# A change to a kernel

A Trainium2 kernel in raw Bass. Each change is traced through the code before it is run; then its result is given, and at the end why.

## The inputs

From the reference program:

~~~python
kernel_name = 'mk_adaln_d1_jaxref_r8_82b141'
~~~

The reference program's inputs, by name, type and shape:

~~~text
L0_attn_hidden_states: float32 [1, 1024, 512]
L0_attn_q_weight: float32 [512, 512]
L0_attn_q_scale: float32 [512]
L0_attn_k_weight: float32 [128, 512]
L0_attn_k_scale: float32 [128]
L0_attn_v_weight: float32 [128, 512]
L0_attn_v_scale: float32 [128]
L0_attn_o_weight: float32 [512, 512]
L0_attn_o_scale: float32 [512]
L0_ffn_gate_w: float32 [16, 512]
L0_ffn_w_gate_up: float32 [16, 256, 512]
L0_ffn_w_down: float32 [16, 512, 128]
L0_ffn_shared_w_gate_up: float32 [1024, 512]
L0_ffn_shared_w_down: float32 [512, 512]
L0_c: float32 [1, 512]
L0_wmod: float32 [512, 3072]
~~~

## The kernel

This version passes the check below. Parts that the changes do not touch are left out, as marked.

~~~python
import concourse.bass as bass
from concourse import mybir
from contextlib import ExitStack
P = 128
S = 1024
D = 512
KC = D // P
TT = S // P
HALF = 512
NH, NKV, DH = 32, 8, 16
G = NH // NKV
# ... lines 12 to 25 stand in the diff
    ALU, ACT, AX = mybir.AluOpType, mybir.ActivationFunctionType, mybir.AxisListType.X
    x_t = x.rearrange("(t p) n -> p t n", p=P)
    out_t = out.rearrange("(t p) n -> p t n", p=P)
    wmod_k = wmod.rearrange("(k p) n -> p k n", p=P)
    ctx = ExitStack()
    with ctx:
        def sb(name, shape, dt=f32):
# ... lines 33 to 39 stand in the diff
        r1 = sb("r1", [P, 12288])
        r2 = sb("r2", [P, TT * D])
        r3 = sb("r3", [P, TT * D])
        rx = sb("rx", [P, TT * D])
        sgu_sb = sb("sgu_sb", [P, KC, 2 * SI])
        r5 = sb("r5", [P, KC * D])
        tmp = sb("tmp", [P, 3, D])
# ... lines 47 to 71 stand in the diff
        sd_sb = r5[:].rearrange("p (k n) -> p k n", k=KC)
        asT = r2[:].rearrange("p (k n) -> p k n", k=KC)
# ... lines 74 to 80 left out
        scol = sb("scol", [P, QK_TILES])
        qk_sc = sb("qk_sc", [P, QK_TILES])
# ... lines 83 to 85 left out
        mcol = sb("mcol", [P, 2, KC])
        stats = sb("stats", [P, TT, 6])
# ... lines 88 to 98 stand in the diff
        both = c_flat[:, 256:400].rearrange("p (t e) -> p t e", e=E)
        cand = rt[:, 0:128].rearrange("p (t e) -> p t e", e=E)
        hot = rt[:, 128:416].rearrange("p (k t e) -> p k t e", k=TOPK, e=E)
        col = sb("col", [P, 6, TT])
        wcol = sb("wcol", [P, TOPK, TT])
        rev = sb("rev", [P, E])
        pos_f = sb("pos_f", [P, TOPK, TT])
# ... lines 106 to 132 stand in the diff
        h2_ready, h2_t, h2T_ready, logits = sem("h2_ready"), sem("h2_t"), sem("h2T_ready"), sem("logits")
        shift_ready, exp_ready, hot_ready, ranks = sem("shift_ready"), sem("exp_ready"), sem("hot_ready"), sem("ranks")
        pos_ready, rows_out, tile_ready = sem("pos_ready"), sem("rows_out"), sem("tile_ready")
        s_gu, s_silu, s_act, s_down, s_added = (sem(n) for n in ("s_gu", "s_silu", "s_act", "s_down", "s_added"))
        xs_in = [sem("xs_in0"), sem("xs_in1")]
        x_tr, xT_ready, gu_mm, sg_ready = sem("x_tr"), sem("xT_ready"), sem("gu_mm"), sem("sg_ready")
        act_ready, act_tr, actT_ready = sem("act_ready"), sem("act_tr"), sem("actT_ready")
        dn_mm, y_ready = sem("dn_mm"), sem("y_ready")
        y_out = [sem("y_out0"), sem("y_out1")]
        got_y = [sem("got_y0"), sem("got_y1")]
# ... lines 143 to 207 stand in the diff
                group(i * 2 + 2, 0)
# ... lines 209 to 220 stand in the diff
            sp.wait_ge(rows_out, 16 * TOPK * TT)
            def load_rows(j, b):
                sp.dma_start(xs[:, b, :], rows_d[bass.ds(j * P, P), :]).then_inc(xs_in[b], 16)
# ... lines 224 to 237 left out
        def _(pool):
# ... lines 239 to 242 left out
            pool.wait_ge(consts, 3)
            nc.gpsimd.affine_select(out=ident[:], in_=ident[:], compare_op=ALU.not_equal, fill=1.0, base=0,
                                    pattern=[[-1, P]], channel_multiplier=1).then_inc(consts, 1)
            nc.gpsimd.affine_select(out=before[:], in_=before[:], compare_op=ALU.is_gt, fill=0.0, base=0,
# ... lines 247 to 278 stand in the diff
                for k in range(TOPK):
                    nc.gpsimd.indirect_dma_start(
# ... lines 281 to 294 left out
        def _(act):
# ... lines 296 to 300 left out
            for h in range(2):
# ... lines 302 to 304 left out
                if h == 0:
                    act.wait_ge(w_in, 16)
                    nc.scalar.activation(absw, signw, ACT.Abs).then_inc(abs_ready, 1)
                    act.wait_ge(abs_ready, 1)
                    nc.scalar.activation(signw, signw, ACT.Sign).then_inc(sign_ready, 1)
            act.wait_ge(wo_in, 16)
# ... lines 311 to 323 stand in the diff
                    for i in range(2):
                        act.wait_ge(scores, g * 32 + (2 * s + i + 1))
# ... lines 326 to 387 left out
        def _(dve):
            linked = [0]
            def link(ins):
                linked[0] += 1
                ins.then_inc(dve_chain, 1)
# ... lines 393 to 410 stand in the diff
                dve.wait_ge(std_ready, h + 1)
                link(V.reciprocal(rstd[:, 4 * h:4 * h + 4], rstd[:, 4 * h:4 * h + 4]))
                for t in range(4 * h, 4 * h + 4):
                    V.tensor_scalar(xn[:, t, :], x_sb[:, t, :], mv[:, t, 0:1], rstd[:, t:t + 1],
                                    ALU.subtract, ALU.mult).then_inc(xn_ready, 1)
# ... lines 416 to 424 stand in the diff
            for n in range(2 * KC):
                half, k = divmod(n, KC)
# ... lines 427 to 456 stand in the diff
                dve.wait_ge(v_ready, half + 1)
            dve.wait_ge(w_sums, 2)
            link(V.tensor_scalar(za, ps[:, 4, :], 1.0 / D, 1e-8, ALU.mult, ALU.max))
            link(V.tensor_tensor(rows[:, 4, :], za, rows[:, 4, :], ALU.mult))
            for j in range(4):
                dve.wait_ge(mod_mm, j + 3)
                src = ps[:, 5 + j % 2, :]
                if j in (0, 3):
# ... lines 465 to 467 left out
                    ins = V.scalar_tensor_tensor(out=rows[:, j, :], in0=z, scalar=1.0, in1=za,
                                                 op0=ALU.subtract, op1=ALU.mult)
                else:
# ... lines 471 to 517 stand in the diff
                V.engine_nop().then_inc(o_mm_read, 1)
                nan_to_num(z, za, zm)
# ... lines 520 to 566 left out
            link(V.tensor_tensor(lg, ps[:, 5, 0:TT * E].rearrange("p (t e) -> p t e", e=E),
                                 cnt[:, 2, :].unsqueeze(1).to_broadcast([P, TT, E]), ALU.add))
            for k in range(TOPK):
# ... lines 570 to 576 stand in the diff
            V.tensor_copy(tile_ei[:], tile_e[:, 1, :]).then_inc(tile_ready, 1)
            for n in range(2 * KC):
# ... lines 579 to 621 left out
        def _(pe):
            T = nc.tensor
            def mm(o, lhsT, rhs, k, n):
                return T.matmul(o, lhsT, rhs, start=(k == 0), stop=(k == n - 1))
# ... lines 626 to 633 stand in the diff
            pe.wait_ge(c_ready, 2)
            for j in range(2):
                pe.wait_ge(wmod_in[j], 16)
                for n in range(KC):
                    for k in range(KC):
                        last = mm(ps[:, 3, KC * j + n:KC * j + n + 1], wmod_ring[:, j, k, n * P:(n + 1) * P],
# ... lines 640 to 642 left out
            for k in range(KC):
                last = mm(ps[:, 4, :], ones[:], absw_o[:, k, :], k, KC)
            last.then_inc(w_sums, 1)
            for n in range(2 * KC):
                half, k = divmod(n, KC)
# ... lines 648 to 676 stand in the diff
                    pe.wait_ge(mod_read, j - 3)
                for k in range(KC):
# ... lines 679 to 708 stand in the diff
                half, kt = divmod(s, TT)
                pe.wait_ge(probs_ready, g * 32 + (2 * s + 2))
                if s == 0:
                    pe.wait_ge(vg_ready, g + 1)
                if kt == 0 and not (first and half == 0):
                    pe.wait_ge(o_read, g * 2 + half)
                for hd in range(G):
                    last = T.matmul(ps[32 * hd:32 * hd + 32, 4, :], vg[:, par, kt, :],
                                    probs[:, (2 * s + hd // 2) % 4, (hd % 2) * HALF:(hd % 2 + 1) * HALF],
# ... lines 718 to 746 stand in the diff
                group(i * 2 + 2, 0)
# ... lines 748 to 755 stand in the diff
                    last = mm(ps[:, t % 2, :], oT[:, m, t * P:(t + 1) * P], signw_o[:, m, :], m, KC)
                last.then_inc(o_mm, 1)
            pe.wait_ge(gate_in, 16)
            for half in range(2):
                pe.wait_ge(h2_ready, 4 * half + 4)
                for k in range(KC):
# ... lines 762 to 764 left out
                    for t in range(4):
                        last = T.transpose(ps[:, 2 + n % 2, t * P:(t + 1) * P],
# ... lines 767 to 864 left out
def kernel(**inputs):
# ... lines 866 to 868 left out
    a = {k.removeprefix("L0_"): np.asarray(v) for k, v in inputs.items()}
    def chunks(w_t):
# ... lines 871 to 881 stand in the diff
        "wgu": a["ffn_w_gate_up"].reshape(E, 2 * I, KC, P).transpose(3, 0, 2, 1).reshape(P, E, KC * 2 * I),
# ... lines 883 to 895 left out
~~~

## The check

Each version is built for the chip and then run in the instruction-level simulator with its race detector on. The run must end, and the outputs must be finite and agree with the reference within bounds. A version can fail by a data race, a semaphore race, a deadlock, NaN or inf, wrong values, a read of memory that it has not written, or a refusal by the build. The simulator fills memory that was never written with NaN and refuses most reads of bytes that still belong to an earlier tile.

## Change 1, to the kernel above

~~~diff
--- before.py
+++ after.py
@@ -12,14 +12,20 @@
 KV = NKV * DH
 QK_TILES = (D + KV) // P
 PARTS = 3
-PAIRS = ((0, 0), (0, 1), (1, 0), (0, 2), (2, 0), (1, 1))
-KROWS = len(PAIRS) * DH
+Q_PARTS_OF = (3, 2, 1)
+KROWS = sum(Q_PARTS_OF) * DH
 AROWS = KROWS + PARTS
 E, I, TOPK = 16, 128, 2
 SI = 512
 TILES = (TOPK * S - E) // P + E
+PARTS_OUT = 32 * QK_TILES
 LN_EPS = 1e-5
 MAX_BANKS = 3
+HALF_UNITS = G * (TT // 2) * 2
+PERIOD = ([("unit", n) for n in (0, 1)] + [("transpose", 1)] + [("unit", n) for n in range(2, HALF_UNITS + 2)]
+          + [("transpose", 0)] + [("unit", n) for n in range(HALF_UNITS + 2, 2 * HALF_UNITS)])
+LEAD = 46
+assert len(PERIOD) % MAX_BANKS == 0
 BIG = 1e6
 def build(nc, x, wqkv, wo, qk_scale, v_scale, o_scale, gate, wgu, wd, sgu, sd, c, wmod, out):
     f32, bf16, i32 = mybir.dt.float32, mybir.dt.bfloat16, mybir.dt.int32
@@ -33,7 +39,10 @@
             return ctx.enter_context(nc.sbuf_tensor(name, shape, dt))
         def sem(name):
             return ctx.enter_context(nc.semaphore(name))
-        q_parts_d = nc.dram_tensor("q_parts_d", [PARTS, D + KV, S], bf16).ap()
+        q_parts_d = nc.dram_tensor("q_parts_d", [NKV, PARTS, DH, G, S], bf16).ap()
+        k_parts_d = nc.dram_tensor("k_parts_d", [PARTS, KV, S], bf16).ap()
+        o_d = nc.dram_tensor("o_d", [NKV, 2, G, 2 * DH, HALF], f32).ap()
+        inv_d = nc.dram_tensor("inv_d", [NKV, 2, G, HALF], f32).ap()
         rows_d = nc.dram_tensor("rows_d", [TILES * P, D], f32).ap()
         moe_d = nc.dram_tensor("moe_d", [TILES * P, D], f32).ap()
         wgu_sb = sb("wgu_sb", [P, E, KC * 2 * I])
@@ -47,25 +56,27 @@
         rows = sb("rows", [P, 5, D])
         c_bc = sb("c_bc", [P, KC, P])
         ident = sb("ident", [P, P])
+        identb = sb("identb", [P, P], bf16)
         before = sb("before", [P, P])
         ones = sb("ones", [P, P])
         x_sb = rx[:].rearrange("p (t n) -> p t n", n=D)
         wmod_ring = r1[:, 0:4096].rearrange("p (b k n) -> p b k n", b=2, k=KC)
-        absw = r1[:, 4096:7168].rearrange("p (k n) -> p k n", k=KC)
-        absw_o = r1[:, 7168:9216].rearrange("p (k n) -> p k n", k=KC)
-        signw = r1[:, 9216:12288].rearrange("p (k n) -> p k n", k=KC)
-        parts_st = r1[:, 4096:5632].bitcast(bf16).rearrange("p (b a n) -> p b a n", b=2, a=PARTS)
+        signw = r1[:, 4096:7168].rearrange("p (k n) -> p k n", k=KC)
+        absw = r1[:, 7168:10240].rearrange("p (k n) -> p k n", k=KC)
+        absw_o = r1[:, 10240:12288].rearrange("p (k n) -> p k n", k=KC)
+        v_sb = r1[:, 10240:12288].rearrange("p (t h n) -> p t h n", t=TT, h=NKV)
+        zq = r1[:, 8704:9728].rearrange("p (b n) -> p b n", b=2)
+        parts_st = r1[:, 7168:8704].bitcast(bf16).rearrange("p (b a n) -> p b a n", b=2, a=PARTS)
         signw_o = r5[:].rearrange("p (k n) -> p k n", k=KC)
         xn = r2[:].rearrange("p (t n) -> p t n", n=D)
         hT = r3[:].rearrange("p (k n) -> p k n", k=KC)
-        q_ring = r1[:, 0:4096].bitcast(bf16).rearrange("p (b h n) -> p b h n", b=2, h=G)
-        k_ring = r1[:, 4096:5120].bitcast(bf16).rearrange("p (b n) -> p b n", b=2)
-        ov = r1[:, 5120:6144].rearrange("p (b n) -> p b n", b=2)
-        vg = r1[:, 6144:6656].rearrange("p (b t n) -> p b t n", b=2, t=TT)
-        v_sb = r1[:, 6656:8704].rearrange("p (t h n) -> p t h n", t=TT, h=NKV)
+        q_ring = r1[:, 0:4096].bitcast(bf16).rearrange("p (b f h n) -> p b f h n", b=2, f=2, h=G)
+        k_all = r1[:, 4096:8192].bitcast(bf16).rearrange("p (h n) -> p h n", h=NKV)
+        ov = r1[:, 8192:9216].rearrange("p (b n) -> p b n", b=2)
+        vg = r1[:, 9216:9728].rearrange("p (b t n) -> p b t n", b=2, t=TT)
         probs = rx[:].rearrange("p (b n) -> p b n", b=4)
         oT = r2[:].rearrange("p (m n) -> p m n", m=KC)
-        den = r3[:].rearrange("p (m n) -> p m n", m=KC)
+        inv = r3[:].rearrange("p (m n) -> p m n", m=KC)
         wd_sb = r1[:, 0:8192].rearrange("p (e n) -> p e n", e=E)
         h2T = r1[:, 8192:12288].rearrange("p (k n) -> p k n", k=KC)
         h2 = r3[:].rearrange("p (t n) -> p t n", n=D)
@@ -88,11 +99,13 @@
         mv = sb("mv", [P, TT, 2])
         rstd = sb("rstd", [P, TT])
         gate_sb = sb("gate_sb", [P, KC, E])
-        mxh = sb("mxh", [P, 2 * G * TT])
-        mxc = sb("mxc", [P, G * TT])
+        mxh = sb("mxh", [P, 2, HALF_UNITS])
         rt = sb("rt", [P, 448])
-        mneg = rt[0:G * TT, 0:2 * P].rearrange("p (a n) -> p a n", n=P)
-        mparts = rt[0:G * TT, 2 * P:2 * P + 192].bitcast(bf16).rearrange("p (a n) -> p a n", n=P)
+        mxc = rt[:, 0:16]
+        mrest = rt[:, 16:48].rearrange("p (a n) -> p a n", a=2)
+        mcols = rt[:, 48:72].bitcast(bf16).rearrange("p (a n) -> p a n", a=PARTS)
+        mparts = rt[0:PARTS * 16, 72:200].bitcast(bf16).rearrange("p (b n) -> p b n", b=2)
+        sums = rt[:, 200:232].rearrange("p (b n) -> p b n", b=2)
         c_flat = c_bc[:].rearrange("p k n -> p (k n)")
         lg = c_flat[:, 0:128].rearrange("p (t e) -> p t e", e=E)
         pr = c_flat[:, 128:256].rearrange("p (t e) -> p t e", e=E)
@@ -106,27 +119,33 @@
         pos = sb("pos", [P, TOPK, TT], i32)
         cnt_i = c_flat[:, 400:432].bitcast(i32).rearrange("p (a e) -> p a e", e=E)
         cnt = sb("cnt", [P, 4, E])
-        tile_no = sb("tile_no", [1, TILES])
+        tile_no = rt[0:1, 416:416 + TILES]
         tile_cmp = tmp[0:1, 2, 0:TILES * E].rearrange("p (j e) -> p j e", e=E)
-        tile_e = mxh[0:1, 0:2 * TILES].rearrange("p (a n) -> p a n", a=2)
+        tile_e = mxh[0:1, :, 0:TILES]
         tile_ei = sb("tile_ei", [1, TILES], i32)
         ps = ctx.enter_context(nc.psum_tensor("ps", [P, 8, HALF], f32))
-        x_in, w_in, wo_in, small_in, c_in = (sem(n) for n in ("x_in", "w_in", "wo_in", "small_in", "c_in"))
+        w_in, wo_in, small_in, c_in = (sem(n) for n in ("w_in", "wo_in", "small_in", "c_in"))
+        x_in = [sem(f"x_in{n}") for n in range(TT // 2)]
         wmod_in = [sem("wmod_in0"), sem("wmod_in1")]
         consts, abs_ready, sign_ready, c_ready = (sem(n) for n in ("consts", "abs_ready", "sign_ready", "c_ready"))
-        w_sums, mod_mm, mod_read = sem("w_sums"), sem("mod_mm"), sem("mod_read")
+        scales_ready, w_sums, mod_mm, mod_read = sem("scales_ready"), sem("w_sums"), sem("mod_mm"), sem("mod_read")
         var_ready, std_ready, xn_ready = sem("var_ready"), sem("std_ready"), sem("xn_ready")
         h_t, hT_ready, qkv_mm, qkv_read = sem("h_t"), sem("hT_ready"), sem("qkv_mm"), sem("qkv_read")
         parts_ready, v_ready, v_ones = sem("parts_ready"), sem("v_ready"), sem("v_ones")
         parts_out = [sem("parts_out0"), sem("parts_out1")]
-        qk_in = [sem("qk_in0"), sem("qk_in1")]
+        k_in = sem("k_in")
+        q_in = [[sem(f"q_in{b}{h}") for h in range(2)] for b in range(2)]
         max_row_in = [sem("max_row_in0"), sem("max_row_in1")]
-        k_ones = sem("k_ones")
-        max_scores, max_read, max_cols = sem("max_scores"), sem("max_read"), sem("max_cols")
-        max_t, max_parts = sem("max_t"), sem("max_parts")
+        k_ones, identb_ready = sem("k_ones"), sem("identb_ready")
+        max_slot, max_read = sem("max_slot"), sem("max_read")
+        max_cols, max_parts = sem("max_cols"), sem("max_parts")
         scores, probs_ready, pv_done = sem("scores"), sem("probs_ready"), sem("pv_done")
         o_read, vg_ready = sem("o_read"), sem("vg_ready")
         o_out = [sem("o_out0"), sem("o_out1")]
+        o_in = [sem("o_in0"), sem("o_in1")]
+        sums_in = [sem("sums_in0"), sem("sums_in1")]
+        inv_out = [sem("inv_out0"), sem("inv_out1")]
+        inv_ready = sem("inv_ready")
         wgu_in, sgu_in, wd_in, sd_in = sem("wgu_in"), sem("sgu_in"), sem("wd_in"), sem("sd_in")
         gate_in, x2_in, zero_ready, zero_out = sem("gate_in"), sem("x2_in"), sem("zero_ready"), sem("zero_out")
         oT_ready, o_mm, o_mm_read = sem("oT_ready"), sem("o_mm"), sem("o_mm_read")
@@ -143,65 +162,107 @@
         out_ready, out_done = sem("out_ready"), sem("out_done")
         dve_chain, act_chain = sem("dve_chain"), sem("act_chain")
         block = ctx.enter_context(nc.Block())
-        def parity(g):
-            return g % 2
+        def slots_before(g, n):
+            if isinstance(g, int) and g == 0:
+                return n - (n > 2)
+            return g * len(PERIOD) + (n - 1)
         @block.sync
         def _(sp):
             sp.dma_start(c_sb[:], c).then_inc(c_in, 16)
             for h in range(2):
-                sp.dma_start(x_sb[:, 4 * h:4 * h + 4, :], x_t[:, 4 * h:4 * h + 4, :]).then_inc(x_in, 16)
+                for t in range(4 * h, 4 * h + 4, 2):
+                    sp.dma_start(x_sb[:, t:t + 2, :], x_t[:, t:t + 2, :]).then_inc(x_in[t // 2], 16)
                 if h == 0:
-                    sp.wait_ge(x_in, 16)
-            sp.dma_start(signw, wqkv).then_inc(w_in, 16)
+                    sp.dma_start(signw, wqkv).then_inc(w_in, 16)
+            for j in range(2):
+                sp.dma_start(wmod_ring[:, j], wmod_k[:, :, j * D:(j + 1) * D]).then_inc(wmod_in[j], 16)
             sp.dma_start(qk_sc[:], qk_scale).then_inc(small_in, 16)
             sp.dma_start(v_sc[:], v_scale.partition_broadcast(P)).then_inc(small_in, 16)
             sp.dma_start(rows[:, 4, :], o_scale.partition_broadcast(P)).then_inc(small_in, 16)
+            sp.dma_start(signw_o, wo).then_inc(wo_in, 16)
             sp.dma_start(gate_sb[:], gate).then_inc(gate_in, 16)
-            for j in range(4):
-                if j >= 2:
-                    sp.wait_ge(mod_mm, j - 1)
+            for j in range(2, 4):
+                sp.wait_ge(mod_mm, j - 1)
                 sp.dma_start(wmod_ring[:, j % 2], wmod_k[:, :, j * D:(j + 1) * D]).then_inc(wmod_in[j % 2], 16)
-                if j == 1:
-                    sp.dma_start(signw_o, wo).then_inc(wo_in, 16)
             for n in range(2 * QK_TILES):
-                half, m = divmod(n, QK_TILES)
+                m, half = divmod(n, 2)
+                cols = slice(half * HALF, (half + 1) * HALF)
                 sp.wait_ge(parts_ready, n + 1)
-                sp.dma_start(q_parts_d[:, m * P:(m + 1) * P, half * HALF:(half + 1) * HALF].rearrange("a p n -> p a n"),
-                             parts_st[:, n % 2]).then_inc(parts_out[n % 2], 16)
+                for b in range(2):
+                    r = slice(b * G * DH, (b + 1) * G * DH)
+                    dst = (k_parts_d[:, r, cols].rearrange("a p n -> p a n") if m == 0 else
+                           q_parts_d[2 * (m - 1) + b, :, :, :, cols].rearrange("a d h n -> (d h) a n"))
+                    sp.dma_start(dst, parts_st[r, n % 2]).then_inc(parts_out[n % 2], 16)
             for b in range(2):
-                sp.wait_ge(parts_out[b], 16 * QK_TILES)
-            def load_group(g, par):
-                for n, (a, b) in enumerate(PAIRS):
-                    q = q_parts_d[a, bass.ds(g * (G * DH), G * DH), :].rearrange("(h d) n -> d h n", d=DH)
-                    sp.dma_start(q_ring[DH * n:DH * n + DH, par], q).then_inc(qk_in[par], 16)
-                    sp.dma_start(k_ring[DH * n:DH * n + DH, par], q_parts_d[b, bass.ds(g * DH + D, DH), :])\
-                        .then_inc(qk_in[par], 16)
-            def load_max(g, par):
-                sp.wait_ge(max_parts, g + 1)
-                for a in range(PARTS):
-                    sp.dma_start(q_ring[KROWS + a:KROWS + a + 1, par], mparts[:, a, :]).then_inc(max_row_in[par], 16)
-            def store_o(g, par, half):
+                sp.wait_ge(parts_out[b], PARTS_OUT)
+            def load_q(g, par, half):
+                cols = slice(half * HALF, (half + 1) * HALF)
+                row = 0
+                for n in Q_PARTS_OF:
+                    sp.dma_start(q_ring[row:row + n * DH, par, half],
+                                 q_parts_d[bass.ds(g, 1), 0:n, :, :, cols].rearrange("g a d h n -> (g a d) h n"))\
+                        .then_inc(q_in[par][half], 16)
+                    row += n * DH
+            def load_max(g, par, half):
+                sp.wait_ge(max_parts, g * 2 + half + 1)
+                sp.dma_start(q_ring[KROWS:AROWS, par, half].rearrange("p h n -> p (h n)"), mparts[:, half, :])\
+                    .then_inc(max_row_in[half], 16)
+            def store_o(g, half):
                 sp.wait_ge(o_read, g * 2 + half + 1)
-                m = g // 2 if isinstance(g, int) else (g - par) // 2
-                for hd in range(G):
-                    row = par * G * DH + hd * DH
-                    for src, dst in ((32 * hd, oT), (32 * hd + DH, den)):
-                        sp.dma_start(dst[row:row + DH, bass.ds(m, 1), half * HALF:(half + 1) * HALF]
-                                     .rearrange("p a n -> p (a n)"),
-                                     ov[src:src + DH, half, :]).then_inc(o_out[half], 16)
+                sp.dma_start(o_d[bass.ds(g, 1), half].rearrange("g h r n -> (g h r) n"), ov[:, half, :])\
+                    .then_inc(o_out[half], 16)
+            def chunk_of(g, par):
+                return g // 2 if isinstance(g, int) else (g - par) // 2
+            def load_o(g, par, half):
+                sp.wait_ge(o_out[half], g * 16 + 16)
+                rows64 = slice(par * G * DH, (par + 1) * G * DH)
+                sp.dma_start(oT[rows64, bass.ds(chunk_of(g, par), 1), half * HALF:(half + 1) * HALF]
+                             .rearrange("p a n -> p (a n)"),
+                             o_d[bass.ds(g, 1), half, :, 0:DH, :].rearrange("g h d n -> (g h) d n"))\
+                    .then_inc(o_in[half], 16)
+                sp.dma_start(sums[:, half, :],
+                             o_d[bass.ds(g, 1), half, :, DH, :].rearrange("g h (c n) -> (g h) c n", n=DH))\
+                    .then_inc(sums_in[half], 16)
+            def load_inv(g, par, half):
+                sp.wait_ge(inv_ready, g * 2 + half + 1)
+                sp.dma_start(inv_d[bass.ds(g, 1), half].rearrange("g h (c n) -> (g h c) n", n=DH), sums[:, half, :])\
+                    .then_inc(inv_out[half], 16)
+                sp.wait_ge(inv_out[half], g * 16 + 16)
+                sp.wait_ge(mod_mm, 6)
+                rows64 = slice(par * G * DH, (par + 1) * G * DH)
+                sp.dma_start(inv[rows64, bass.ds(chunk_of(g, par), 1), half * HALF:(half + 1) * HALF]
+                             .rearrange("p a n -> p (a n)"),
+                             inv_d[bass.ds(g, 1), half].rearrange("g h n -> (g h) n").unsqueeze(1)
+                             .to_broadcast([G, DH, HALF])).then_inc(o_in[half], 16)
             sp.wait_ge(mod_mm, 6)
-            load_group(0, 0)
-            load_group(1, 1)
-            load_max(0, 0)
+            row = 0
+            for part, n in enumerate(Q_PARTS_OF):
+                for _ in range(n):
+                    sp.dma_start(k_all[row:row + DH], k_parts_d[part].rearrange("(h d) n -> d h n", d=DH))\
+                        .then_inc(k_in, 16)
+                    row += DH
+            for g in range(2):
+                for half in range(2):
+                    load_q(g, g, half)
+            load_max(0, 0, 0)
             def group(g, par, first=False, last=False, loads=True):
                 if not first:
-                    store_o(g - 1, 1 - par, 1)
-                store_o(g, par, 0)
+                    store_o(g - 1, 1)
+                    load_o(g - 1, 1 - par, 1)
+                load_max(g, par, 1)
+                if not first:
+                    load_inv(g - 1, 1 - par, 1)
+                if loads:
+                    sp.wait_ge(scores, g * 32 + 16)
+                    load_q(g + 2, par, 0)
+                store_o(g, 0)
+                load_o(g, par, 0)
                 if not last:
-                    load_max(g + 1, 1 - par)
+                    load_max(g + 1, 1 - par, 0)
+                load_inv(g, par, 0)
                 if loads:
                     sp.wait_ge(scores, g * 32 + 32)
-                    load_group(g + 2, par)
+                    load_q(g + 2, par, 1)
             group(0, 0, first=True)
             with sp.Fori(0, 2) as i:
                 group(i * 2 + 1, 1)
@@ -209,12 +270,12 @@
             group(5, 1)
             group(6, 0, loads=False)
             group(7, 1, last=True, loads=False)
-            store_o(7, 1, 1)
+            store_o(7, 1)
+            load_o(7, 1, 1)
+            load_inv(7, 1, 1)
             sp.wait_ge(pv_done, NKV * 16)
             for h in range(2):
                 sp.dma_start(x_sb[:, 4 * h:4 * h + 4, :], x_t[:, 4 * h:4 * h + 4, :]).then_inc(x2_in, 16)
-            for half in range(2):
-                sp.wait_ge(o_out[half], NKV * 2 * G * 16)
             sp.dma_start(wd_sb, wd).then_inc(wd_in, 16)
             sp.wait_ge(o_mm, TT)
             sp.dma_start(sd_sb, sd).then_inc(sd_in, 16)
@@ -247,32 +308,44 @@
                                     pattern=[[1, P]], channel_multiplier=-1).then_inc(consts, 1)
             nc.gpsimd.iota(rev[:], pattern=[[-1, E]], base=E, channel_multiplier=0,
                            allow_small_or_imprecise_dtypes=True).then_inc(consts, 1)
-            nc.gpsimd.iota(tile_no[:], pattern=[[1, TILES]], base=0, channel_multiplier=0,
+            nc.gpsimd.iota(tile_no, pattern=[[1, TILES]], base=0, channel_multiplier=0,
                            allow_small_or_imprecise_dtypes=True).then_inc(consts, 1)
             pool.wait_ge(zero_ready, 1)
+            pool.wait_ge(consts, 6)
+            nc.gpsimd.tensor_copy(identb[:], ident[:]).then_inc(identb_ready, 1)
+            pool.wait_ge(w_sums, 2)
+            pool.wait_ge(identb_ready, 1)
+            nc.gpsimd.memset(v_sb[:, :, :, DH:2 * DH], 1.0).then_inc(v_ones, 1)
             pool.dma_start(rows_d.rearrange("(t p) n -> p t n", p=P),
                            wgu_sb[:, 0:1, 0:D].to_broadcast([P, TILES, D])).then_inc(zero_out, 16)
+            for b in range(2):
+                pool.wait_ge(parts_out[b], PARTS_OUT)
+            pool.wait_ge(mod_mm, 6)
+            pool.wait_ge(v_ones, 1)
+            nc.gpsimd.memset(k_all[KROWS:AROWS, :, :], 1.0).then_inc(k_ones, 1)
             pool.dma_start(sgu_sb[:], sgu).then_inc(sgu_in, 16)
-            pool.wait_ge(w_sums, 2)
-            nc.gpsimd.memset(v_sb[:, :, :, DH:2 * DH], 1.0).then_inc(v_ones, 1)
-            for b in range(2):
-                pool.wait_ge(parts_out[b], 16 * QK_TILES)
-            pool.wait_ge(v_ones, 1)
-            nc.gpsimd.memset(k_ring[KROWS:AROWS, :, :], 1.0).then_inc(k_ones, 1)
             pool.wait_ge(v_ready, 2)
             pool.wait_ge(k_ones, 1)
             pool.wait_ge(zero_out, 16)
             def group_v(g, par):
-                nc.gpsimd.tensor_copy(vg[:, par],
-                                      v_sb[:, :, bass.ds(g, 1), :].rearrange("p t a n -> p t (a n)"))\
+                nc.gpsimd.tensor_copy(vg[:, par], v_sb[:, :, bass.ds(g, 1), :].rearrange("p t a n -> p t (a n)"))\
                     .then_inc(vg_ready, 1)
                 pool.dma_start(wgu_sb[:, bass.ds(g * 2, 2), :], wgu[:, bass.ds(g * 2, 2), :]).then_inc(wgu_in, 16)
+            def divide(m):
+                for half in range(2):
+                    pool.wait_ge(o_in[half], m * 64 + 64)
+                    pool.wait_ge(vg_ready, 2)
+                    o = oT[:, bass.ds(m, 1), half * HALF:(half + 1) * HALF].rearrange("p a n -> p (a n)")
+                    nc.gpsimd.tensor_tensor(o, o, inv[:, bass.ds(m, 1), half * HALF:(half + 1) * HALF]
+                                            .rearrange("p a n -> p (a n)"), ALU.mult).then_inc(oT_ready, 1)
             group_v(0, 0)
             group_v(1, 1)
-            with pool.Fori(0, 3) as i:
+            with pool.Fori(0, KC - 1) as i:
                 for par in range(2):
                     pool.wait_ge(pv_done, i * 32 + (par + 1) * 16)
                     group_v(i * 2 + (par + 2), par)
+                divide(i)
+            divide(KC - 1)
             pool.wait_ge(pos_ready, 1)
             pool.wait_ge(h2_ready, TT)
             for t in range(TT):
@@ -311,13 +384,21 @@
             nc.scalar.activation(absw_o, signw_o, ACT.Abs).then_inc(abs_ready, 1)
             act.wait_ge(abs_ready, 2)
             nc.scalar.activation(signw_o, signw_o, ACT.Sign).then_inc(sign_ready, 1)
+            for n in range(2 * QK_TILES):
+                act.wait_ge(qkv_mm, n + 1)
+                if n == 0:
+                    act.wait_ge(scales_ready, 1)
+                if n >= 2:
+                    act.wait_ge(parts_ready, n - 1)
+                nc.scalar.activation(zq[:, n % 2, :], ps[:, 2 + n % 2, :], ACT.Copy,
+                                     scale=scol[:, n // 2:n // 2 + 1]).then_inc(qkv_read, 1)
             for j in range(4, 6):
                 act.wait_ge(mod_mm, j - 1)
                 act.dma_start(wmod_ring[:, j % 2], wmod_k[:, :, j * D:(j + 1) * D]).then_inc(wmod_in[j % 2], 16)
             def read_o(g, half):
                 act.wait_ge(pv_done, g * 16 + 8 * half + 8)
                 if not (isinstance(g, int) and g == 0):
-                    act.wait_ge(o_out[half], g * (2 * G * 16))
+                    act.wait_ge(o_out[half], g * 16)
                 nc.scalar.activation(ov[:, half, :], ps[:, 4, :], ACT.Copy).then_inc(o_read, 1)
             def group(g, first=False):
                 for s in range(16):
@@ -393,18 +474,17 @@
                 dve.wait_ge(dve_chain, linked[0])
             V = nc.vector
             def nan_to_num(v, a, mask):
-                link(V.tensor_scalar(mask, v, 0.0, 0.0, ALU.mult, ALU.not_equal))
-                link(V.tensor_scalar(a, v, 0.0, BIG, ALU.max, ALU.min))
-                link(V.scalar_tensor_tensor(out=a, in0=v, scalar=0.0, in1=a, op0=ALU.min, op1=ALU.add))
-                link(V.tensor_scalar(a, a, -BIG, None, ALU.max))
+                V.tensor_scalar(mask, v, 0.0, 0.0, ALU.mult, ALU.not_equal)
+                link(V.tensor_scalar(a, v, BIG, -BIG, ALU.min, ALU.max))
+                link(V.scalar_tensor_tensor(out=a, in0=v, scalar=0.0, in1=a, op0=ALU.max, op1=ALU.min))
                 link(V.copy_predicated(v, mask, a))
             z, za, zm = tmp[:, 0, :], tmp[:, 1, :], tmp[:, 2, :].bitcast(i32)
             def norm_stats(t):
                 link(V.bn_stats(stats[:, t, :], x_sb[:, t, :]))
                 link(V.bn_aggr(mv[:, t, :], stats[:, t, :]))
             for h in range(2):
-                dve.wait_ge(x_in, 16 * (h + 1))
                 for t in range(4 * h, 4 * h + 4):
+                    dve.wait_ge(x_in[t // 2], 16)
                     norm_stats(t)
                 V.tensor_scalar(rstd[:, 4 * h:4 * h + 4], mv[:, 4 * h:4 * h + 4, 1], LN_EPS, None, ALU.add)\
                     .then_inc(var_ready, 1)
@@ -416,9 +496,9 @@
             dve.wait_ge(w_sums, 1)
             dve.wait_ge(small_in, 48)
             link(V.tensor_scalar(scol[:], ps[:, 0, 0:QK_TILES], 1.0 / D, 1e-8, ALU.mult, ALU.max))
-            link(V.tensor_tensor(scol[:], scol[:], qk_sc[:], ALU.mult))
             link(V.tensor_scalar(za[:, 0:KV], ps[:, 1, 0:KV], 1.0 / D, 1e-8, ALU.mult, ALU.max))
             link(V.tensor_tensor(v_sc[:], za[:, 0:KV], v_sc[:], ALU.mult))
+            V.tensor_tensor(scol[:], scol[:], qk_sc[:], ALU.mult).then_inc(scales_ready, 1)
             dve.wait_ge(mod_mm, 2)
             for j in range(2):
                 link(V.tensor_scalar(mcol[:, j, :], ps[:, 3, KC * j:KC * j + KC], float(j), None, ALU.add))
@@ -427,30 +507,25 @@
                 dve.wait_ge(h_t, n + 1)
                 V.tensor_scalar(hT[:, k, half * HALF:(half + 1) * HALF], ps[:, n % 2, :],
                                 mcol[:, 1, k:k + 1], mcol[:, 0, k:k + 1], ALU.mult, ALU.add).then_inc(hT_ready, 1)
-            n = 0
+            for n in range(2 * QK_TILES):
+                v = zq[:, n % 2, :]
+                dve.wait_ge(qkv_read, n + 1)
+                nan_to_num(v, za, zm)
+                if n >= 2:
+                    dve.wait_ge(parts_out[n % 2], 32 * (n // 2))
+                st = parts_st[:, n % 2]
+                link(V.tensor_copy(st[:, 0, :], v))
+                link(V.tensor_tensor(v, v, st[:, 0, :], ALU.subtract))
+                link(V.tensor_copy(st[:, 1, :], v))
+                V.tensor_tensor(st[:, 2, :], v, st[:, 1, :], ALU.subtract).then_inc(parts_ready, 1)
+                dve.wait_ge(parts_ready, n + 1)
+            dve.wait_ge(w_sums, 2)
             for half in range(2):
-                for m in range(QK_TILES):
-                    u = half * (QK_TILES + 1) + m
-                    dve.wait_ge(qkv_mm, u + 1)
-                    link(V.tensor_scalar(z, ps[:, 2 + u % 2, :], scol[:, m:m + 1], None, ALU.mult))
-                    V.engine_nop().then_inc(qkv_read, 1)
-                    nan_to_num(z, za, zm)
-                    if n >= 2:
-                        dve.wait_ge(parts_out[n % 2], 16 * (n // 2))
-                    st = parts_st[:, n % 2]
-                    link(V.tensor_copy(st[:, 0, :], z))
-                    link(V.tensor_tensor(z, z, st[:, 0, :], ALU.subtract))
-                    link(V.tensor_copy(st[:, 1, :], z))
-                    ins = V.tensor_tensor(st[:, 2, :], z, st[:, 1, :], ALU.subtract)
-                    ins.then_inc(parts_ready, 1)
-                    dve.wait_ge(parts_ready, n + 1)
-                    n += 1
-                u = half * (QK_TILES + 1) + QK_TILES
+                u = 2 * QK_TILES + half
                 dve.wait_ge(qkv_mm, u + 1)
                 link(V.tensor_tensor(z.rearrange("p (t n) -> p t n", n=KV),
                                      ps[:, 2 + u % 2, :].rearrange("p (t n) -> p t n", n=KV),
                                      v_sc[:].unsqueeze(1).to_broadcast([P, 4, KV]), ALU.mult))
-                V.engine_nop().then_inc(qkv_read, 1)
                 nan_to_num(z, za, zm)
                 V.tensor_copy(v_sb[:, 4 * half:4 * half + 4, :, 0:DH],
                               z.rearrange("p (t h n) -> p t h n", t=4, h=NKV)).then_inc(v_ready, 1)
@@ -471,47 +546,57 @@
                     ins = V.tensor_scalar(rows[:, j, :], src, 1.0 if j == 2 else 0.0, None, ALU.add)
                 ins.then_inc(mod_read, 1)
                 dve.wait_ge(mod_read, j + 1)
-            def group_max(g, base):
-                for n in range(2 * G * TT):
-                    dve.wait_ge(max_scores, g * 64 + (n + 1))
-                    V.reduce_max(mxh[:, n:n + 1], ps[:, 5 + n % MAX_BANKS, :], AX).then_inc(max_read, 1)
-                dve.wait_ge(max_read, g * 64 + 64)
-                pairs = mxh[:].rearrange("p (n k) -> p n k", k=2)
-                V.tensor_tensor(mxc[:], pairs[:, :, 0], pairs[:, :, 1], ALU.max).then_inc(max_cols, 1)
-                dve.wait_ge(max_cols, g + 1)
-                dve.wait_ge(max_t, g + 1)
-                k = [0]
-                def step(ins):
-                    k[0] += 1
+            def period(g, first=False, divisors=(1, 0), wait_sent=True, chain=None):
+                for n, (kind, u) in enumerate(PERIOD):
+                    if first and (kind, u) == ("transpose", 1):
+                        continue
+                    dve.wait_ge(max_slot, slots_before(g, n) + 1)
+                    bank = ps[:, 5 + n % MAX_BANKS, :]
+                    if kind == "unit":
+                        half, u = divmod(u, HALF_UNITS)
+                        V.reduce_max(mxh[:, half, u:u + 1], bank, AX).then_inc(max_read, 1)
+                        if u == HALF_UNITS - 1:
+                            dve.wait_ge(max_read, slots_before(g, n) + 1)
+                            split_max(g, half, chain)
+                    else:
+                        read_parts(g - 1 if u else g, u, slots_before(g, n), bank, wait_sent)
+                    if n == 4 and 1 in divisors:
+                        reciprocals(g - 2, 1)
+                    if n == 37 and 0 in divisors:
+                        reciprocals(g - 1, 0)
+            def split_max(g, half, chain):
+                def step(k, ins):
                     ins.then_inc(dve_chain, 1)
-                    dve.wait_ge(dve_chain, g * 4 + (base + k[0]))
-                step(V.tensor_scalar(mneg[:, 0, :], ps[0:G * TT, 5, 0:P], -1.0, None, ALU.mult))
-                return step
-            def split_max(step, g):
-                step(V.tensor_copy(mparts[:, 0, :], mneg[:, 0, :]))
-                step(V.tensor_tensor(mneg[:, 1, :], mneg[:, 0, :], mparts[:, 0, :], ALU.subtract))
-                step(V.tensor_copy(mparts[:, 1, :], mneg[:, 1, :]))
-                V.tensor_tensor(mparts[:, 2, :], mneg[:, 1, :], mparts[:, 1, :], ALU.subtract)\
-                    .then_inc(max_parts, 1)
-                dve.wait_ge(max_parts, g + 1)
+                    dve.wait_ge(dve_chain, g * 8 + (chain + 4 * half + k))
+                if half or not isinstance(g, int) or g > 0:
+                    dve.wait_ge(max_parts, g * 2 + half)
+                pairs = mxh[:, half, :].rearrange("p (n k) -> p n k", k=2)
+                step(1, V.tensor_tensor(mxc, pairs[:, :, 0], pairs[:, :, 1], ALU.max))
+                step(2, V.tensor_scalar(mcols[:, 0, :], mxc, -1.0, None, ALU.mult))
+                step(3, V.scalar_tensor_tensor(out=mrest[:, 0, :], in0=mxc, scalar=-1.0, in1=mcols[:, 0, :],
+                                               op0=ALU.mult, op1=ALU.subtract))
+                step(4, V.tensor_copy(mcols[:, 1, :], mrest[:, 0, :]))
+                V.tensor_tensor(mcols[:, 2, :], mrest[:, 0, :], mcols[:, 1, :], ALU.subtract).then_inc(max_cols, 1)
+            def read_parts(g, half, before_it, bank, wait_sent):
+                if wait_sent:
+                    dve.wait_ge(max_row_in[half], g * 16)
+                V.tensor_copy(mparts[:, half, :], bank[0:PARTS * 16, 0:P]).then_inc(max_parts, 1)
+                dve.wait_ge(max_parts, g * 2 + half + 1)
+                V.sem_inc(max_read, 1)
+            def reciprocals(g, half):
+                dve.wait_ge(sums_in[half], g * 16 + 16)
+                V.reciprocal(sums[:, half, :], sums[:, half, :]).then_inc(inv_ready, 1)
             base = linked[0]
-            split_max(group_max(0, base), 0)
-            with dve.Fori(0, 3) as i:
-                for par in range(2):
-                    g = i * 2 + (par + 1)
-                    step = group_max(g, base)
-                    dve.wait_ge(max_row_in[par], i * 48 + 48)
-                    split_max(step, g)
-            step = group_max(NKV - 1, base)
-            dve.wait_ge(max_row_in[0], 4 * 48)
-            split_max(step, NKV - 1)
-            linked[0] = base + 4 * NKV
-            for half in range(2):
-                dve.wait_ge(o_out[half], NKV * 2 * G * 16)
-            for m in range(KC):
-                link(V.reciprocal(den[:, m, :], den[:, m, :]))
-                V.tensor_tensor(oT[:, m, :], oT[:, m, :], den[:, m, :], ALU.mult).then_inc(oT_ready, 1)
-            dve.wait_ge(oT_ready, KC)
+            period(0, first=True, divisors=(), wait_sent=False, chain=base)
+            period(1, divisors=(0,), wait_sent=False, chain=base)
+            with dve.Fori(2, NKV) as g:
+                period(g, chain=base)
+            dve.wait_ge(max_slot, slots_before(NKV, 2) + 1)
+            read_parts(NKV - 1, 1, slots_before(NKV, 2), ps[:, 5 + 2, :], True)
+            reciprocals(NKV - 2, 1)
+            reciprocals(NKV - 1, 0)
+            reciprocals(NKV - 1, 1)
+            linked[0] = base + 8 * NKV
             for t in range(TT):
                 dve.wait_ge(o_mm, t + 1)
                 link(V.tensor_tensor(z, ps[:, t % 2, :], rows[:, 4, :], ALU.mult))
@@ -570,7 +655,7 @@
                 link(V.tensor_tensor(cand, lg, hot[:, k, 0:TT, :], ALU.mult))
                 link(V.tensor_reduce(pos_f[:, k, :], cand, AX, ALU.add))
             V.tensor_copy(pos[:], pos_f[:]).then_inc(pos_ready, 1)
-            link(V.tensor_tensor(tile_cmp, tile_no[:].unsqueeze(2).to_broadcast([1, TILES, E]), cnt[0:1, 1, :].unsqueeze(1).to_broadcast([1, TILES, E]),
+            link(V.tensor_tensor(tile_cmp, tile_no.unsqueeze(2).to_broadcast([1, TILES, E]), cnt[0:1, 1, :].unsqueeze(1).to_broadcast([1, TILES, E]),
                                  ALU.is_ge))
             link(V.tensor_reduce(tile_e[:, 0, :], tile_cmp, AX, ALU.add))
             link(V.tensor_scalar(tile_e[:, 1, :], tile_e[:, 0, :], float(E - 1), None, ALU.min))
@@ -626,8 +711,9 @@
             pe.wait_ge(consts, 5)
             pe.wait_ge(abs_ready, 1)
             for m in range(QK_TILES):
+                w = D if m == 0 else (m - 1) * P
                 for k in range(KC):
-                    mm(ps[:, 0, m:m + 1], absw[:, k, m * P:(m + 1) * P], ones[:, 0:1], k, KC)
+                    mm(ps[:, 0, m:m + 1], absw[:, k, w:w + P], ones[:, 0:1], k, KC)
             for k in range(KC):
                 last = mm(ps[:, 1, 0:KV], ones[:], absw[:, k, D + KV:], k, KC)
             last.then_inc(w_sums, 1)
@@ -648,29 +734,30 @@
                 if k == 0:
                     pe.wait_ge(xn_ready, 4 * half + 4)
                 if n == 0:
-                    pe.wait_ge(dve_chain, 2 * TT + 2 + 4)
+                    pe.wait_ge(scales_ready, 1)
                 if n >= 2:
                     pe.wait_ge(hT_ready, n - 1)
                 for t in range(4):
                     last = T.transpose(ps[:, n % 2, t * P:(t + 1) * P], xn[:, 4 * half + t, k * P:(k + 1) * P], ident[:])
                 last.then_inc(h_t, 1)
             pe.wait_ge(sign_ready, 1)
-            for half in range(2):
-                pe.wait_ge(hT_ready, KC * (half + 1))
-                for m in range(QK_TILES + 1):
-                    u = half * (QK_TILES + 1) + m
-                    if u >= 2:
-                        pe.wait_ge(qkv_read, u - 1)
-                    o = ps[:, 2 + u % 2, :]
-                    if m < QK_TILES:
+            for u in range(2 * QK_TILES + 2):
+                m, half = divmod(u, 2)
+                if u < 2:
+                    pe.wait_ge(hT_ready, KC * (half + 1))
+                else:
+                    pe.wait_ge(qkv_read, u - 1)
+                o = ps[:, 2 + u % 2, :]
+                if m < QK_TILES:
+                    w = D if m == 0 else (m - 1) * P
+                    for k in range(KC):
+                        last = mm(o, signw[:, k, w:w + P], hT[:, k, half * HALF:(half + 1) * HALF], k, KC)
+                else:
+                    for t in range(4):
                         for k in range(KC):
-                            last = mm(o, signw[:, k, m * P:(m + 1) * P], hT[:, k, half * HALF:(half + 1) * HALF], k, KC)
-                    else:
-                        for t in range(4):
-                            for k in range(KC):
-                                a = half * HALF + t * P
-                                last = mm(o[:, t * KV:(t + 1) * KV], hT[:, k, a:a + P], signw[:, k, D + KV:], k, KC)
-                    last.then_inc(qkv_mm, 1)
+                            a = half * HALF + t * P
+                            last = mm(o[:, t * KV:(t + 1) * KV], hT[:, k, a:a + P], signw[:, k, D + KV:], k, KC)
+                last.then_inc(qkv_mm, 1)
             for j in range(2, 6):
                 pe.wait_ge(wmod_in[j % 2], 16 * (j // 2 + 1))
                 if j >= 4:
@@ -679,30 +766,41 @@
                     last = mm(ps[:, 5 + j % 2, :], c_bc[:, k, :], wmod_ring[:, j % 2, k, :], k, KC)
                 last.then_inc(mod_mm, 1)
             pe.wait_ge(mod_read, 4)
-            def max_scores_of(g, par, n, first=False):
-                hd, t, kh = n // (2 * TT), (n // 2) % TT, n % 2
-                if n == 0:
-                    pe.wait_ge(qk_in[par], 16 * 2 * len(PAIRS) * (g // 2 + 1) if isinstance(g, int)
-                               else (g - par) * 96 + 192)
-                if n >= MAX_BANKS:
-                    pe.wait_ge(max_read, g * 64 + (n - MAX_BANKS + 1))
-                elif n == 0 and not first:
-                    pe.wait_ge(max_parts, g)
-                T.matmul(ps[:, 5 + n % MAX_BANKS, :], q_ring[0:KROWS, par, hd, t * P:(t + 1) * P],
-                         k_ring[0:KROWS, par, kh * HALF:(kh + 1) * HALF], start=True, stop=True)\
-                    .then_inc(max_scores, 1)
-            def max_transpose(g):
-                pe.wait_ge(max_cols, g + 1)
-                T.transpose(ps[0:G * TT, 5, 0:P], mxc[:], ident[:]).then_inc(max_t, 1)
+            def max_slots(g, par, start, count, first=False):
+                for n in range(start, min(start + count, len(PERIOD))):
+                    kind, u = PERIOD[n]
+                    if first and (kind, u) == ("transpose", 1):
+                        continue
+                    if not first:
+                        pe.wait_ge(max_read, slots_before(g, n) + (1 - MAX_BANKS))
+                    elif n >= MAX_BANKS:
+                        pe.wait_ge(max_read, slots_before(g, n - MAX_BANKS) + (n != 5))
+                    bank = ps[:, 5 + n % MAX_BANKS, :]
+                    if kind == "unit":
+                        half, v = divmod(u, HALF_UNITS)
+                        hd, t, kh = v // TT, half * (TT // 2) + (v // 2) % (TT // 2), v % 2
+                        if v == 0:
+                            pe.wait_ge(q_in[par][half], q_loads(g, par))
+                        T.matmul(bank, q_ring[0:KROWS, par, half, hd, (t % 4) * P:(t % 4 + 1) * P],
+                                 keys(g, 0, KROWS, kh * HALF, HALF), start=True, stop=True).then_inc(max_slot, 1)
+                    else:
+                        pe.wait_ge(max_cols, (g * 2 if u else g * 2 + 1))
+                        T.matmul(bank[0:PARTS * 16, 0:P], mcols.rearrange("p a n -> p (a n)"),
+                                    identb[:], start=True, stop=True).then_inc(max_slot, 1)
+            def keys(g, row, rows_, col, n):
+                return k_all[row:rows_, bass.ds(g, 1), col:col + n].rearrange("p a n -> p (a n)")
+            def q_loads(g, par):
+                per = 16 * len(Q_PARTS_OF)
+                return per * (g // 2 + 1) if isinstance(g, int) else (g - par) * (per // 2) + per
             def score(g, par, s, i, first=False):
                 half, kt = divmod(s, TT)
-                if s == 0 and i == 0:
-                    pe.wait_ge(max_row_in[par], 48 * (g // 2 + 1) if isinstance(g, int) else (g - par) * 24 + 48)
+                if kt == 0 and i == 0:
+                    pe.wait_ge(max_row_in[half], g * 16 + 16)
                 if not (first and s == 0):
                     pe.wait_ge(probs_ready, g * 32 + (2 * s + i - 1))
                 for j in range(2):
-                    last = T.matmul(ps[:, 2 * i + j, :], k_ring[0:AROWS, par, kt * P:(kt + 1) * P],
-                                    q_ring[0:AROWS, par, 2 * i + j, half * HALF:(half + 1) * HALF],
+                    last = T.matmul(ps[:, 2 * i + j, :], keys(g, 0, AROWS, kt * P, P),
+                                    q_ring[0:AROWS, par, half, 2 * i + j, :],
                                     start=True, stop=True)
                 last.then_inc(scores, 1)
             def pv(g, par, s, first=False):
@@ -718,29 +816,36 @@
                                     start=(kt == 0), stop=(kt == TT - 1))
                 last.then_inc(pv_done, 1)
             def group(g, par, first=False, last=False):
-                n = 0
-                def maxima(count):
-                    nonlocal n
+                done = 0
+                def slots(count):
+                    nonlocal done
                     for _ in range(count):
-                        if not last and n < 2 * G * TT:
-                            max_scores_of(g + 1, 1 - par, n)
-                            n += 1
+                        n = LEAD + done
+                        done += 1
+                        if n < len(PERIOD):
+                            max_slots(g, par, n, 1, first=first)
+                        elif n - len(PERIOD) < (3 if last else LEAD):
+                            n -= len(PERIOD)
+                            if not last:
+                                max_slots(g + 1, 1 - par, n, 1)
+                            elif n == 2:
+                                max_slots(g + 1, 1 - par, n, 1)
                 for s in range(16):
                     score(g, par, s, 0, first)
-                    maxima(2)
+                    slots(2)
                     score(g, par, s, 1, first)
-                    maxima(2)
+                    slots(2)
                     if s > 0:
                         pv(g, par, s - 1, first)
                     elif not first:
                         pv(g - 1, 1 - par, 15)
-                    maxima(1)
-                    if s == 13 and not last:
-                        max_transpose(g + 1)
+                    if s % 8 == 3:
+                        slots(1)
+                slots(len(PERIOD) - done)
             pe.wait_ge(k_ones, 1)
-            for n in range(2 * G * TT):
-                max_scores_of(0, 0, n, first=True)
-            max_transpose(0)
+            pe.wait_ge(k_in, 16 * sum(Q_PARTS_OF))
+            pe.wait_ge(identb_ready, 1)
+            max_slots(0, 0, 0, LEAD, first=True)
             group(0, 0, first=True)
             with pe.Fori(0, 3) as i:
                 group(i * 2 + 1, 1)
@@ -748,8 +853,9 @@
             group(NKV - 1, 1, last=True)
             pv(NKV - 1, 1, 15)
             pe.wait_ge(sign_ready, 2)
-            pe.wait_ge(oT_ready, KC)
             for t in range(TT):
+                if t % 4 == 0:
+                    pe.wait_ge(oT_ready, 2 * KC - 1 + t // 4)
                 if t >= 2:
                     pe.wait_ge(o_mm_read, t - 1)
                 for m in range(KC):
@@ -871,11 +977,13 @@
         return w_t.reshape(-1, P, w_t.shape[-1]).transpose(1, 0, 2)
     def columns(v):
         return v.reshape(-1, P).T
+    def by_group(v):
+        return v.reshape(NKV, G, DH, -1).transpose(0, 2, 1, 3).reshape(v.shape)
     arrays = {
         "x": a["attn_hidden_states"].reshape(S, D),
-        "wqkv": chunks(np.concatenate([a["attn_q_weight"], a["attn_k_weight"], a["attn_v_weight"]]).T),
+        "wqkv": chunks(np.concatenate([by_group(a["attn_q_weight"]), a["attn_k_weight"], a["attn_v_weight"]]).T),
         "wo": chunks(a["attn_o_weight"].T),
-        "qk_scale": columns(np.concatenate([a["attn_q_scale"], a["attn_k_scale"]])),
+        "qk_scale": columns(np.concatenate([a["attn_k_scale"], by_group(a["attn_q_scale"])])),
         "v_scale": a["attn_v_scale"],
         "o_scale": a["attn_o_scale"],
         "gate": chunks(a["ffn_gate_w"].T),
~~~

### Trace

1. Hunks in order.
- Constants: `Q_PARTS_OF`, `PERIOD`, `LEAD = 46`, `PARTS_OUT`.
- DRAM: `q_parts_d` reshaped; `k_parts_d`, `o_d`, `inv_d` added.
- SBUF: `r1` views moved (`signw`, `absw`, `v_sb`, `zq`, `parts_st`, `k_all`, `ov`, `vg`); `inv` over `r3`; `mxc`, `mrest`, `mcols`, `mparts`, `sums`, `tile_no` in `rt`; `identb` added.
- Semaphores: `max_slot`, `q_in`, `k_in`, `o_in`, `sums_in`, `inv_out`, `inv_ready`, `scales_ready`, `identb_ready`; `x_in` split.
- SP: new load order, DRAM round trips for O and the sums.
- Pool: `identb`, `k_all` ones, `divide`.
- ACT: scaled copy of PSUM into `zq`.
- DVE: new `nan_to_num`, split loop, `period`, reciprocals.
- PE: reordered QKV units, `max_slots`, scores from `k_all`, tail of the last group.
- Host: heads reordered.

2. Constants. `HALF_UNITS` = 4·4·2 = 32. `PERIOD` has units 0,1 at n = 0,1; transpose 1 at n = 2; units 2..33 at n = 3..34; transpose 0 at n = 35; units 34..63 at n = 36..65. Length 66, divisible by 3. `KROWS` = 96, `AROWS` = 99. `PARTS_OUT` = 160: five units per buffer with two DMAs of 16 each, so it matches.

3. `r1` overlays. Are `zq` (8704:9728) and `parts_st` (7168:8704) written while PE still reads `absw`? ACT waits `scales_ready`, which DVE raises after `w_sums` 1, and the DVE writes come later still. `v_sb` lies over `absw_o`; Pool and DVE both wait `w_sums` 2. `k_all` (4096:8192) covers `signw` and overlaps `parts_st`: SP and Pool both wait `parts_out` 160 and `mod_mm` 6, and PE finishes its matmuls in program order (the Trainium skill's tensor-engine page), so the QKV matmuls are over by then.

4. QKV units. ACT writes `zq[n % 2]` after `parts_ready >= n - 1`, the completion of unit n−2. PE unit 10 waits `qkv_read` 9, so bank 2 from n = 8 has been read; unit 11 waits 10. Column order: K comes first in `scol`, `w` and `qk_scale` alike. `nan_to_num`: in `a`, v = 5 gives min(5,5), v = −5 gives min(0,−5), and values beyond ±1e6 clamp; `copy_predicated` takes `a` only where `mask` is nonzero. Nothing is wrong there.

5. Layout of the maxima. v = hd·8 + t·2 + kh, so a pair index is hd·4 + t. `mcols` is [128, 48]; times `identb` it gives [48, 128], row a·16 + hd·4 + t. Sent to [3, 2048] this lands at hd·512 + t·128 + p, which is `q_ring`'s "(h n)". The `rt` ranges 0:16, 16:48, 48:72, 72:200, 200:232, 416:447 are disjoint from each other.

6. Is `mparts[:, 0]` overwritten in `period(1, ..., wait_sent=False)` while the DMA of group 0 reads it? That slot (n = 35 of period 1) is issued by PE in `group(0)`, after `score(0, 0, 0, 0)` waited `max_row_in[0] >= 16`. DVE then waits `max_slot` for it, so the order is carried through PE.

7. `q_ring` reuse. `load_q(g + 2, par, 0)` follows `scores >= g*32 + 16`. The remaining 20 max slots of group g are issued by about s = 4, ahead of score 16 on PE, so both kinds of reader are done. Half 1 follows score 32. `q_loads`: 48 per half and group; dynamic (g−par)·24 + 48 agrees.

8. O path. `o_in[half]` gets 16 from `load_o` and 16 from `load_inv` per group, 64 per pair, matching `m * 64 + 64`. `sums[:, half]` is reloaded only after SP waited `inv_out`. Could the reciprocals stall in mid-run? Period g at n = 4 needs the sums of (g−2, 1); PE issues `pv(g-2, 15)` at s = 0 of group g−1, and that slot comes near s = 5, so SP can bring them. At n = 37 the sums of (g−1, 0) need PV through s = 8 of group g−1, and the slot is reached near s = 13. These waits can be met.

9. Slot counts, first trips. Period 0 skips n = 2: `max_slots(0, 0, 0, LEAD, first=True)` issues 45, then `group(0)` issues n = 46..65, 20 more: 65 in all. DVE's last wait there is `slots_before(0, 65) + 1` = 65. Period 1, n = 0: DVE waits 65 + 1 = 66, and PE waits `max_read` 63, the read of period 0's n = 63. Correct. Period 0, n = 5 waits 2 reads because bank 7 has not been used: also right.

10. Middle trip, period 4: n = 0 waits 4·66 − 1 + 1 = 264, and 65 + 3·66 = 263 slots precede it. Each group makes 16·4 + 2 = 66 slot calls: 20 finish its own period, 46 lead the next. `V.sem_inc(max_read, 1)` follows the wait on `max_parts`, so reads count one per slot too.

11. Last trip. Periods 1..7 issue 66 slots each: 65 + 462 = 527. DVE's period 7 ends waiting 7·66 + 64 + 1 = 527, which is reached. Then in `group(NKV - 1, 1, last=True)` calls with n − 66 < 3 remain, but only `elif n == 2:` issues anything: `max_slots(g + 1, 1 - par, n, 1)`, the transpose for group 7, half 1. Slots 0 and 1 of period 8 are not issued.

12. Can that transpose issue? It waits `max_read >= slots_before(8, 2) - 2` = 529 − 2 = 527, reached; and `max_cols >= 16`, reached after group 7's second `split_max`. It issues and brings `max_slot` to 528.

13. DVE now runs `dve.wait_ge(max_slot, slots_before(NKV, 2) + 1)`, and `slots_before(8, 2)` = 8·66 + 1 = 529, so it waits for 530. Does anything else raise `max_slot`? Its only increments are the two matmuls in `max_slots`; the name is new in this change, so unchanged left-out lines cannot use it. The value stops at 528, two short: precisely the two slots that the last group leaves out.

14. Consequence. DVE never reaches `read_parts(NKV - 1, 1, ...)`, `max_parts` stays at 15, and SP's `load_max(7, 1, 1)` waits for 16. PE at s = 8 of group 7 waits `max_row_in[1] >= 128`, which that DMA would supply. ACT, Pool and SP all stop behind it.

15. Remaining places. `k_in` is waited at 96 = 6·16; `oT_ready` at 7 and 8 fits two increments per `divide` in order; `inv` over `hT` is guarded by `mod_mm` 6. `Copy` with a per-partition `scale` is within the documented ACTIVATE form, scale as a pointer operand.

16. Weighing. No race or illegal operand was found ahead of group 7. The final `max_slot` wait of 530 against a greatest value of 528 fails on every schedule, so the forecast is that the run hangs in the last attention group.

Verdict before the run: it deadlocks (chance of passing: 3 in 100).

### Result

The version failed with a semaphore race.

~~~text
SemaphoreRace: SP (I-340) increments semaphore 150:o_in0 from 64 to 80 and is not ordered after Pool (I-615)'s wait for it >= 64, which can be met by SP (I-131) (incremented it to 16), SP (I-139) (incremented it to 32), SP (I-238) (incremented it to 48), SP (I-262) (incremented it to 64) and also by SP (I-139) (incremented it to 32), SP (I-238) (incremented it to 48), SP (I-262) (incremented it to 64) and this update: on hardware the wait may pass after either.
~~~

## Trying a fix

The message concerns `o_in0`. Pool's wait for 64 is `divide(0)`, half 0; I-131, I-139, I-238 and I-262 are `load_o` and `load_inv` of groups 0 and 1. The increment from 64 to 80 is `load_o` of group 2. SP never waits on `o_in`: `sums_in`, `inv_ready` and `inv_out` do not count the `oT` transfer. So group 2's increment can stand in for that of I-131. The change's new counter set this off; step 8 checked only its totals. SP must see all earlier increments before adding more: `g * 32` in `load_o`, which covers both halves without making SP wait for Pool. Separately, steps 11 to 13 hold: the last group omits two slots, so `max_slot` ends at 528 while DVE asks 530. That wait needs 528.

~~~diff
--- before.py
+++ after.py
@@ -215,4 +215,5 @@
                 return g // 2 if isinstance(g, int) else (g - par) // 2
             def load_o(g, par, half):
+                sp.wait_ge(o_in[half], g * 32)
                 sp.wait_ge(o_out[half], g * 16 + 16)
                 rows64 = slice(par * G * DH, (par + 1) * G * DH)
@@ -592,5 +593,5 @@
             with dve.Fori(2, NKV) as g:
                 period(g, chain=base)
-            dve.wait_ge(max_slot, slots_before(NKV, 2) + 1)
+            dve.wait_ge(max_slot, slots_before(NKV, 2) - 1)
             read_parts(NKV - 1, 1, slots_before(NKV, 2), ps[:, 5 + 2, :], True)
             reciprocals(NKV - 2, 1)
~~~

Before `load_o` of group g, exactly two transfers per earlier group and half have been issued, so `g * 32` is reachable and every later increment follows those that Pool counted. Group 0 waits for zero, which passes. The DVE wait becomes 528, the last transpose's own increment, and lets `max_parts` reach 16. The new SP wait depends only on transfers already issued, so it closes no cycle. The risk is a further fault in the tail, which has not yet run. Chance of passing: 80 in 100.

The patched version passed the check.

The run confirms that both edits together pass; neither was tested alone, and the patched version was not run on a chip. The patch cures the race: every increment that `divide` counts has landed before SP adds more. For odd g the new wait orders more than the fault needs, because both groups of a pair belong to one count.

## Why change 1 failed

For DMA increments such as these, the rule is that one which a wait does not count must be ordered after the wait, or after the increments that it does count. The message states the race, and the Trainium skill's DMA page agrees: DMAs in flight that share a semaphore can fill each other's count. Neither order held here: Pool issues `group_v(2, 0)` before `divide(0)`, so group 2 needs nothing from that wait, and SP never waits on `o_in`.

Before the change, DVE waited once per half for `NKV * 2 * G * 16`, the total of all increments, so none could come later.

The second fault, found in the trace, has a plainer rule: a wait must not ask for more than its producers ever supply.

The trace in hindsight. Step 8 went wrong: "64 per pair, matching `m * 64 + 64`". It checked the total and assumed that only those four DMAs could supply it. The printed Pool loop calls `group_v` for groups 2 and 3 before `divide(0)`, and none of the waits that SP passes before group 2's `load_o` is on `o_in`. That already let a fifth increment in. Step 16's "No race" falls with it.

The hang of steps 11 to 14 recounts correctly. It lies in group 7 and the race in group 2, so the check stopped before reaching it; the hang itself was not seen in a run. The patched version asks for `slots_before(NKV, 2) - 1`, which is 528.

To carry over. When a semaphore gets more increments than a wait counts, check beyond the total that each uncounted one is ordered after the wait, or after the increments that the wait counts, by tracing what it depends on; either order is enough. Finding a certain hang late in a kernel does not settle which fault is met first.
